# A change to a kernel

A Trainium2 kernel in Tile for eight cores. Each change is traced through the code before it is run; then its result is given, and at the end why.

## The inputs

From the reference program:

~~~python
kernel_name = 'mk_seq_postln_d1_jaxref_r8_63142f'
~~~

The reference program's inputs, by name, type and shape, before any split over the cores:

~~~text
L0_attn_x: bfloat16 [16, 512, 128]
L0_attn_Wq: bfloat16 [128, 128]
L0_attn_bq: bfloat16 [128]
L0_attn_Wk: bfloat16 [128, 128]
L0_attn_bk: bfloat16 [128]
L0_attn_Wv: bfloat16 [128, 128]
L0_attn_bv: bfloat16 [128]
L0_attn_Wo: bfloat16 [128, 128]
L0_attn_bo: bfloat16 [128]
L0_ffn_Wg: bfloat16 [128, 8]
L0_ffn_We: bfloat16 [8, 128, 128]
L0_ffn_be: bfloat16 [8, 128]
~~~

## The kernel

This version passes the check below.

~~~python
import numpy as np
import ml_dtypes
from collections import deque
from contextlib import ExitStack
import concourse.bass as bass
from concourse import mybir
BF = mybir.dt.bfloat16
F32 = mybir.dt.float32
AF = mybir.ActivationFunctionType
OP = mybir.AluOpType
AX = mybir.AxisListType
ET = mybir.EngineType
bf16 = ml_dtypes.bfloat16
def input_shard_spec():
    return {"L0_attn_x": (("core_a", "core_b", "hbm"), None, None)}
def _consts():
    c = {}
    I = np.eye(128, dtype=np.float32)
    R = np.zeros((128, 128), np.float32)
    for h in range(16):
        for d in range(8):
            if d < 4:
                R[h * 8 + d + 4, h * 8 + d] = -1.0
            else:
                R[h * 8 + d - 4, h * 8 + d] = 1.0
    C = I - 1.0 / 128
    row0 = np.zeros((128, 128), np.float32)
    row0[0] = 1.0
    c["mats"] = np.concatenate([I, R], 1).astype(bf16)
    c["mats2"] = np.concatenate([C, np.zeros((128, 8)), np.full((128, 1), 1 / 128, np.float32), row0], 1).astype(bf16)
    theta = 1250.0 ** (-2.0 * np.arange(4) / 8)
    pos = np.arange(1, 513)
    ang = theta[:, None].astype(np.float32) * pos[None, :].astype(np.float32)
    cos = np.tile(np.cos(ang), (32, 1))
    sin = np.tile(np.sin(ang), (32, 1))
    s = 1 / np.sqrt(8.0)
    cs = np.stack([cos * s, sin * s, cos, sin], 1).astype(bf16)
    c["cs"] = np.stack([cs[:, :, :256], cs[:, :, 256:]], 0)
    km = np.zeros((128, 16), np.float32)
    for p in range(128):
        km[p, p // 8] = 1
    c["km"] = km
    return c
def kernel(tc, ins, outs):
    nc = tc.nc
    K = _consts()
    x, out = ins["L0_attn_x"], outs[0]
    d_mats = nc.inline_tensor(K["mats"], name="c_mats")
    d_mats2 = nc.inline_tensor(K["mats2"], name="c_mats2")
    d_cs = nc.inline_tensor(K["cs"], name="c_cs")
    d_km = nc.inline_tensor(K["km"], name="c_km")
    W = {k: ins["L0_attn_" + k] for k in ("Wq", "Wk", "Wv", "Wo", "bq", "bk", "bv", "bo")}
    with ExitStack() as es:
        cp = es.enter_context(tc.sbuf_pool(name="const", bufs=1))
        wk = es.enter_context(tc.sbuf_pool(name="work", bufs=4))
        sm = es.enter_context(tc.sbuf_pool(name="small", bufs=5))
        pp = es.enter_context(tc.sbuf_pool(name="ptiles", bufs=20))
        M_BUFS = 3
        U = [(0, 0, (0, 1)), (0, 1, (0, 1)), (1, 0, (0, 1)), (1, 1, (0,)), (1, 1, (1,))]
        ps_s = es.enter_context(tc.psum_pool(name="ps_s", bufs=2))
        ps_o = es.enter_context(tc.psum_pool(name="ps_o", bufs=1))
        ps_m = es.enter_context(tc.psum_pool(name="ps_m", bufs=M_BUFS))
        mats = cp.tile([128, 256], BF, name="mats")
        ident, rotm = mats[:, 0:128], mats[:, 128:256]
        M = cp.tile([128, 265], BF, name="M")
        cen, row0 = M[:, 0:128], M[:, 137:265]
        xs = [cp.tile([128, 2, 128], BF, name=f"xs{u}") for u in range(4)]
        w_sb = {k: cp.tile([128, 128], BF, name="w" + k) for k in ("Wq", "Wk", "Wv", "Wo")}
        cs = [cp.tile([128, 4, 256], BF, name=f"cs{i}") for i in range(2)]
        km = cp.tile([128, 16], F32, name="km")
        we = cp.tile([128, 8, 128], BF, name="we")
        bcol = {k: cp.tile([128, 1], BF, name="c" + k) for k in ("bq", "bk", "bv", "bo")}
        beS = cp.tile([128, 2, 128], BF, name="beS")
        def ldx(eng, u):
            eng.dma_start(out=xs[u][:], in_=x[u // 2, (u % 2) * 256:(u % 2) * 256 + 256].rearrange("(t p) d -> p t d", p=128))
        def ldb(eng, k):
            eng.dma_start(out=bcol[k][:], in_=W[k].rearrange("(p o) -> p o", o=1))
        nc.sync.dma_start(out=mats[:], in_=d_mats[:, :])
        nc.scalar.dma_start(out=w_sb["Wq"][:], in_=W["Wq"][:, :])
        ldx(nc.sync, 0)
        nc.scalar.dma_start(out=w_sb["Wk"][:], in_=W["Wk"][:, :])
        ldb(nc.sync, "bq")
        ldb(nc.scalar, "bk")
        nc.scalar.preload_act_table_set("natural_log_exp_and_others")
        nc.sync.dma_start(out=cs[0][:], in_=d_cs[0])
        nc.sync.dma_start(out=km[:], in_=d_km[:, :])
        nc.sync.dma_start(out=w_sb["Wv"][:], in_=W["Wv"][:, :])
        ldx(nc.sync, 1)
        nc.sync.dma_start(out=cs[1][:], in_=d_cs[1])
        ldx(nc.sync, 2)
        ldx(nc.sync, 3)
        nc.sync.dma_start(out=M[:], in_=d_mats2[:, :])
        nc.sync.dma_start(out=M[:, 128:136], in_=ins["L0_ffn_Wg"][:, :])
        nc.sync.dma_start(out=w_sb["Wo"][:], in_=W["Wo"][:, :])
        ldb(nc.sync, "bv")
        ldb(nc.sync, "bo")
        va = [cp.tile([128, 2, 16, 9], BF, name=f"va{u}") for u in range(4)]
        kM = [cp.tile([128, 16, 256], BF, name=f"kM{u}") for u in range(4)]
        onesm = cp.tile([128, 512], BF, name="onesm")
        nc.vector.memset(onesm[:], 1.0)
        nc.gpsimd.memset(va[0][:], 1.0)
        nc.gpsimd.memzero(kM[2][:])
        nc.gpsimd.memset(va[2][:], 1.0)
        nc.gpsimd.memset(va[1][:], 1.0)
        nc.gpsimd.memzero(kM[1][:])
        nc.gpsimd.memset(va[3][:], 1.0)
        nc.gpsimd.memzero(kM[3][:])
        nc.gpsimd.dma_start(out=we[:], in_=ins["L0_ffn_We"].rearrange("e d h -> d e h"))
        nc.gpsimd.memzero(beS[:])
        for i in range(2):
            nc.gpsimd.dma_start(out=beS[8 * i:8 * i + 8, i, :], in_=ins["L0_ffn_be"][:, :])
        epsc = cp.tile([128, 2], F32, name="epsc")
        nc.vector.memset(epsc[:, 0:1], 1e-5)
        nc.vector.memset(epsc[:, 1:2], 1e-10)
        dpad = [cp.tile([128, 128], BF, name=f"dpad{i}") for i in range(5)]
        for t in dpad:
            nc.gpsimd.memzero(t[:])
        brow = cp.tile([128, 138], BF, name="brow")
        nc.gpsimd.memzero(brow[:])
        wqT = cp.tile([128, 256], BF, name="wqT")
        wkT = cp.tile([128, 256], BF, name="wkT")
        wvT = cp.tile([128, 128], BF, name="wvT")
        woM = cp.tile([128, 138], BF, name="woM")
        brot = cp.tile([128, 2], F32, name="brot")
        bres = cp.tile([128, 1], F32, name="bres")
        csg = cp.tile([128, 8], F32, name="csg")
        xT = [cp.tile([128, 256], BF, name=f"xT{u}") for u in range(4)]
        qT = [cp.tile([128, 256], BF, name=f"qT{u}") for u in range(4)]
        oT = [cp.tile([128, 128 * len(u[2])], BF, name=f"oT{i}") for i, u in enumerate(U)]
        res = [cp.tile([128, len(u[2]), 128], BF, name=f"res{i}") for i, u in enumerate(U)]
        every = [cp.tile([128, 8, 128 * len(u[2])], BF, name=f"every{i}") for i, u in enumerate(U)]
        m_live = []
        late = []
        def m_free():
            return len(m_live) < M_BUFS or not m_live[len(m_live) - M_BUFS]
        def mt(shape, dt=F32, nm="m"):
            assert m_free()
            m_live.append(True)
            return len(m_live) - 1, ps_m.tile(shape, dt, name=nm, tag="m")
        def mfree(ix):
            m_live[ix] = False
        def slots(k=1):
            while any(len(m_live) + i >= M_BUFS and m_live[len(m_live) + i - M_BUFS] for i in range(k)):
                yield
        def wprep(k, dst, n, act):
            ix, p = mt([128, 512])
            nc.tensor.matmul(p[:, :n], w_sb[k][:], mats[:, :n], start=True, stop=True)
            if act:
                nc.scalar.copy(dst[:], p[:, :n])
            else:
                nc.vector.tensor_copy(out=dst[:], in_=p[:, :n])
            mfree(ix)
        def prep_late():
            yield from slots()
            ix, p = mt([128, 512])
            nc.tensor.matmul(p[:, :137], w_sb["Wo"][:], M[:, :137], start=True, stop=True)
            nc.tensor.matmul(p[:, 256:264], onesm[:, :128], M[:, 128:136], start=True, stop=True)
            yield
            nc.vector.tensor_copy(out=woM[:, :137], in_=p[:, :137])
            nc.vector.tensor_copy(out=csg[:], in_=p[:, 256:264])
            mfree(ix)
            yield
            yield from slots()
            ix, p = mt([128, 512])
            nc.tensor.matmul(p[:1, :137], bcol["bo"][:], M[:, :137], start=True, stop=False)
            nc.tensor.matmul(p[:1, :137], bcol["bv"][:], woM[:, :137], start=False, stop=True)
            nc.tensor.matmul(p[:, 256:257], cen, bcol["bo"][:], start=True, stop=False)
            nc.tensor.matmul(p[:, 256:257], woM[:, 0:128], bcol["bv"][:], start=False, stop=True)
            yield
            nc.vector.tensor_copy(out=brow[:1, :137], in_=p[:1, :137])
            nc.vector.tensor_copy(out=bres[:], in_=p[:, 256:257])
            mfree(ix)
            late.append(True)
        def xpose_pe(w):
            ix, p = mt([128, 2, 128], BF, "mt")
            for i in range(2):
                nc.tensor.transpose(p[:, i], xs[w][:, i], ident)
            return ix, p
        def xpose_dve(w, ixp):
            ix, p = ixp
            nc.vector.tensor_copy(out=xT[w][:], in_=p[:].rearrange("a b c -> a (b c)"))
            mfree(ix)
        def rope_mm(w, src):
            ix, p = mt([128, 2, 256])
            for r in range(2):
                nc.tensor.matmul(p[:, r], src[:, r * 128:(r + 1) * 128], xT[w][:], start=True, stop=True)
            return ix, p
        def rope_dve(w, ixp, dst, bk, bi, ci):
            ix, p = ixp
            t = wk.tile([128, 2, 256], BF, name="ropet")
            for r in range(2):
                bias = bcol[bk][:] if r == 0 else brot[:, bi:bi + 1]
                nc.vector.scalar_tensor_tensor(t[:, r], p[:, r], bias, cs[w % 2][:, ci + r], op0=OP.add, op1=OP.mult)
            nc.vector.tensor_add(dst, t[:, 0], t[:, 1])
            mfree(ix)
        kk = [cp.tile([128, 256], BF, name=f"kk{w}") for w in range(4)]
        def mask(w, h):
            nc.vector.tensor_scalar(kM[w][:, h], kk[w][:], km[:, h:h + 1], None, op0=OP.mult)
        def masks(w):
            for h in range(16):
                if w == 2 and 4 <= h < 8:
                    mask(w, h)
                else:
                    nc.sync.dma_start(out=kM[w][8 * h:8 * h + 8, h], in_=kk[w][8 * h:8 * h + 8, :])
        def v_pe(w):
            ix, p = mt([128, 2, 128])
            for kb in range(2):
                nc.tensor.matmul(p[:, kb], xT[w][:, kb * 128:(kb + 1) * 128], wvT[:], start=True, stop=True)
            return ix, p
        def v_dve(w, ixp):
            ix, p = ixp
            nc.vector.tensor_copy(out=va[w][:, :, :, 0:8], in_=p[:].rearrange("p k (h d) -> p k h d", d=8))
            mfree(ix)
        def proj(w):
            yield from slots()
            a = xpose_pe(w)
            yield
            xpose_dve(w, a)
            yield
            yield from slots(2)
            pq = rope_mm(w, wqT)
            pk = rope_mm(w, wkT)
            yield
            rope_dve(w, pq, qT[w][:], "bq", 0, 0)
            rope_dve(w, pk, kk[w][:], "bk", 1, 2)
            yield
            yield from slots()
            a = v_pe(w)
            masks(w)
            yield
            v_dve(w, a)
        def post(u, tail=False):
            b, H, qts = U[u]
            nt = len(qts)
            w = b * 2 + H
            o0 = qts[0] * 128
            B = [128, nt, 8]
            po = po_t[u]
            rs = sm.tile([128, 2, 16], F32, name="rs")[:, :nt]
            nc.vector.reciprocal(rs, po[:, :, :, 8])
            on = wk.tile([128, 2, 16, 8], BF, name="on")[:, :nt]
            nc.vector.tensor_tensor(on, po[:, :, :, 0:8], rs.unsqueeze(3).to_broadcast([128, nt, 16, 8]), op=OP.mult)
            po_free.append(u)
            yield
            yield from slots()
            ix, p = mt([128, 2, 128], BF, "mt")
            for i in range(nt):
                nc.tensor.transpose(p[:, i], on[:, i].rearrange("p h d -> p (h d)"), ident)
            yield
            nc.vector.tensor_copy(out=oT[u][:], in_=p[:, :nt].rearrange("a b c -> a (b c)"))
            mfree(ix)
            yield
            xTu, oTu = xT[w][:, o0:o0 + 128 * nt], oT[u][:]
            xv = xTu.rearrange("d (p i) -> d i p", i=nt)
            ov = oTu.rearrange("d (p i) -> d i p", i=nt)
            while not late:
                yield
            yield from slots(2)
            ir, r = mt([128, nt, 256])
            for i in range(nt):
                nc.tensor.matmul(r[:, i, :137], row0, brow[:, :137], start=True, stop=False)
                nc.tensor.matmul(r[:, i, :137], xv[:, i], M[:, :137], start=False, stop=False)
                nc.tensor.matmul(r[:, i, :137], ov[:, i], woM[:, :137], start=False, stop=True)
            ix, p = mt([128, 512])
            nc.tensor.matmul(p[:, :128 * nt], cen, xTu, start=True, stop=False)
            nc.tensor.matmul(p[:, :128 * nt], woM[:, 0:128], oTu, start=False, stop=True)
            yield
            lg = sm.tile([128, 2, 8], F32, name="lg")[:, :nt]
            mean = sm.tile([128, 2], F32, name="mean")[:, :nt]
            st = sm.tile([128, 2, 6], F32, name="st")[:, :nt]
            mv = sm.tile([128, 2, 2], F32, name="mv")[:, :nt]
            for i in range(nt):
                nc.vector.bn_stats(st[:, i], r[:, i, 0:128])
            nc.vector.tensor_copy(out=mean, in_=r[:, :, 136])
            for i in range(nt):
                nc.vector.bn_aggr(mv[:, i], st[:, i])
            nc.vector.tensor_tensor(lg, csg[:].unsqueeze(1).to_broadcast(B), mean.unsqueeze(2).to_broadcast(B), op=OP.mult)
            nc.vector.tensor_tensor(lg, r[:, :, 128:136], lg, op=OP.subtract)
            mfree(ir)
            top = sm.tile([128, 2, 8], F32, name="top")[:, :nt]
            rcT = wk.tile([128, 256], BF, name="rcT")
            nc.vector.tensor_scalar(rcT[:, :128 * nt], p[:, :128 * nt], bres[:], None, op0=OP.add)
            mfree(ix)
            for i in range(nt):
                nc.vector.max(top[:, i], lg[:, i])
            rcv = rcT[:, :128 * nt].rearrange("d (p i) -> d i p", i=nt)
            yield
            yield
            lnv = sm.tile([128, 2], F32, name="lnv")[:, :nt]
            rstd = sm.tile([128, 2], F32, name="rstd")[:, :nt]
            std = sm.tile([128, 2], F32, name="std")[:, :nt]
            nc.scalar.activation(lnv, mv[:, :, 1], AF.Ln, bias=epsc[:, 0:1])
            nc.scalar.activation(rstd, lnv, AF.Exp, scale=-0.5)
            nc.scalar.activation(std, lnv, AF.Exp, scale=0.5)
            yield
            e = sm.tile([128, 2, 8], F32, name="e")[:, :nt]
            for i in range(nt):
                nc.vector.tensor_scalar(e[:, i], lg[:, i], top[:, i, 0:1], rstd[:, i:i + 1], op0=OP.subtract, op1=OP.mult)
            yield
            ee = sm.tile([128, 2, 8], F32, name="ee")[:, :nt]
            nc.scalar.activation(ee, e, AF.Exp)
            yield
            em = sm.tile([128, 2, 8], F32, name="em")[:, :nt]
            den = sm.tile([128, 2], F32, name="den")[:, :nt]
            for i in range(nt):
                nc.vector.scalar_tensor_tensor(em[:, i], lg[:, i], top[:, i, 1:2], ee[:, i], op0=OP.is_ge, op1=OP.mult)
            nc.vector.reduce_sum(den, em, axis=AX.X)
            rden = sm.tile([128, 2], F32, name="rden")[:, :nt]
            nc.vector.reciprocal(rden, den)
            disp = sm.tile([128, 2, 8], F32, name="disp")[:, :nt]
            nc.vector.tensor_tensor(disp, em, rden.unsqueeze(2).to_broadcast(B), op=OP.mult)
            dp = dpad[u]
            nc.vector.tensor_tensor(dp[:, 0:8 * nt].rearrange("p (a b) -> p a b", b=8), disp, std.unsqueeze(2).to_broadcast(B), op=OP.mult)
            prod = wk.tile([128, 2, 8, 128], BF, name="prod")
            dT = sm.tile([128, 128], BF, name="dT")
            pend = []
            def dve_prod():
                ix, p, i, eh = pend.pop(0)
                if eh < 0:
                    nc.vector.tensor_copy(out=dT[:], in_=p[:])
                elif tail and eh == 1:
                    for k in range(4):
                        nc.scalar.activation(prod[:, i, eh * 4 + k], p[:, k], AF.Copy, scale=disp[:, i, eh * 4 + k:eh * 4 + k + 1])
                else:
                    nc.vector.tensor_tensor(prod[:, i, eh * 4:eh * 4 + 4], p[:],
                                            disp[:, i, eh * 4:eh * 4 + 4].unsqueeze(2).to_broadcast([128, 4, 128]), op=OP.mult)
                mfree(ix)
            for i in range(nt):
                for eh in range(2):
                    if pend:
                        dve_prod()
                    yield from slots()
                    ix, p = mt([128, 4, 128])
                    nc.tensor.matmul(p[:], rcv[:, i], we[:, eh * 4:eh * 4 + 4], start=True, stop=True)
                    pend.append((ix, p, i, eh))
                    yield
            dve_prod()
            yield from slots()
            ix, p = mt([128, 128], BF, "mt")
            nc.tensor.transpose(p[:], dp[:], ident)
            pend.append((ix, p, 0, -1))
            yield
            dve_prod()
            yield
            yield from slots()
            ix, acc = mt([128, nt, 128])
            for i in range(nt):
                nc.tensor.matmul(acc[:, i], rcv[:, i], ident, start=True, stop=False)
                nc.tensor.matmul(acc[:, i], dT[:], beS[:, i], start=False, stop=False)
                for ex in range(8):
                    nc.tensor.matmul(acc[:, i], ident, prod[:, i, ex], start=False, stop=(ex == 7))
                if i < nt - 1:
                    yield
            yield
            st2 = sm.tile([128, 2, 6], F32, name="st2")[:, :nt]
            mv2 = sm.tile([128, 2, 2], F32, name="mv2")[:, :nt]
            for i in range(nt):
                nc.vector.bn_stats(st2[:, i], acc[:, i])
            for i in range(nt):
                nc.vector.bn_aggr(mv2[:, i], st2[:, i])
            vv = sm.tile([128, 2], F32, name="vv")[:, :nt]
            nc.vector.scalar_tensor_tensor(vv, mv[:, :, 1], 1e-5, mv2[:, :, 1], op0=OP.mult, op1=OP.add)
            yield
            yield
            nc.scalar.activation(vv, vv, AF.Ln, bias=epsc[:, 1:2])
            rstd2 = sm.tile([128, 2], F32, name="rstd2")[:, :nt]
            nc.scalar.activation(rstd2, vv, AF.Exp, scale=-0.5)
            yield
            for i in range(nt):
                nc.vector.tensor_scalar(res[u][:, i], acc[:, i], mv2[:, i, 0:1], rstd2[:, i:i + 1], op0=OP.subtract, op1=OP.mult)
            mfree(ix)
            with tc.collective(replica_groups=[list(range(8))], shared_outs=[every[u][:]], sems=1) as cc:
                (recv,) = cc.sems
                inc = cc.remote_dma_broadcast_einops(every[u][:], res[u][:].rearrange("p i d -> p (i d)"), remote_sem=recv, repeat="R p f -> S p R f")
                cc.wait_inc(recv, inc, acquire=[every[u][:]])
            if nt == 2:
                ovw = out.rearrange("(r c) (h p i) d -> c h p r (i d)", c=2, h=2, i=2)[b, H]
            else:
                ovw = out.rearrange("(r c) (t p) d -> c t p r d", c=2, p=128)[b, 2 * H + qts[0]]
            nc.sync.dma_start(out=ovw, in_=every[u][:])
        def mk(u, heads, kb):
            b, H, qts = U[u]
            qs = [q for q in qts if 2 * H + q >= kb]
            w = 128 * len(qs)
            n = 1024 // w
            return [(u, [(h, kb, i * w, w) for i, h in enumerate(heads[g:g + n])]) for g in range(0, len(heads), n)]
        lo, hi = list(range(8)), list(range(8, 16))
        S = []
        for u, hd, kbs in ((0, lo, (0, 1)), (0, hi, (0, 1)), (1, lo, (0, 1)), (2, lo, (0, 1)), (2, hi, (0, 1)),
                           (1, hi, (0, 1)), (1, lo, (2, 3)), (1, hi, (2, 3)),
                           (3, lo, (2, 0, 1)), (3, hi, (2, 0, 1)), (4, lo, (3, 0, 1, 2)), (4, hi, (3, 0, 1, 2))):
            for kb in kbs:
                S += mk(u, hd, kb)
        pts = {}
        blk = {}
        po_t = {}
        done_g = set()
        cnt_u = {u: 16 * len(U[u][2]) for u in range(len(U))}
        def emit_scores(n):
            u, s = S[n]
            b, H, qts = U[u]
            sc = ps_s.tile([128, 1024], F32, name="sc")
            q1 = (qts[-1] + 1) * 128
            for h, kb, c0, w in s:
                nc.tensor.matmul(sc[:, c0:c0 + w], kM[b * 2 + kb // 2][:, h, (kb % 2) * 128:(kb % 2) * 128 + 128],
                                 qT[b * 2 + H][:, q1 - w:q1], start=True, stop=True)
            return sc
        def emit_exp(n, sc):
            u, s = S[n]
            b, H, qts = U[u]
            pt = pp.tile([128, 1024], BF, name="pt")
            nc.scalar.activation(pt[:], sc[:], AF.Exp)
            pts[n] = pt
            kb, w = s[0][1], s[0][3]
            q0 = qts[-1] + 1 - w // 128
            for h, _, c0, _ in s:
                for j in range(w // 128):
                    blk[(u, q0 + j, h, kb)] = (n, c0 + 128 * j)
            if 2 * H + q0 == kb:
                v = pt[:].rearrange("p (c x) -> p c x", x=w)[:, :, 0:128]
                nc.gpsimd.affine_select(out=v, in_=v, pattern=[[0, 1024 // w], [1, 128]], compare_op=OP.is_ge,
                                        fill=0.0, base=0, channel_multiplier=-1)
            out_g = []
            for h, _, _, _ in s:
                for q in qts:
                    if (u, q, h) not in done_g and all((u, q, h, k) in blk for k in range(2 * H + q + 1)):
                        done_g.add((u, q, h))
                        out_g.append((u, q, h))
            return out_g
        def emit_pv(g):
            u, q, h = g
            b, H, qts = U[u]
            if u not in po_t:
                po_t[u] = ps_o.tile([128, len(qts), 16, 9], F32, name="po")
            po = po_t[u]
            kbs = sorted(range(2 * H + q + 1), key=lambda k: blk[(u, q, h, k)][0])
            for j, kb in enumerate(kbs):
                n, c0 = blk[(u, q, h, kb)]
                nc.tensor.matmul(po[:, q - qts[0], h, :], pts[n][:, c0:c0 + 128], va[b * 2 + kb // 2][:, kb % 2, h, :],
                                 start=(j == 0), stop=(j == len(kbs) - 1))
            cnt_u[u] -= 1
            if cnt_u[u] == 0:
                gens.append(post(u, tail=(u == len(U) - 1)))
            return len(kbs)
        po_free = []
        gens = []
        def advance():
            for g in list(gens):
                try:
                    next(g)
                except StopIteration:
                    gens.remove(g)
        with tc.manual_schedule(engines={ET.PE, ET.Activation, ET.DVE}):
            ix, p = mt([128, 512])
            for _ in range(5):
                nc.tensor.matmul(p[:], onesm[:, :128], onesm[:], start=True, stop=True)
            mfree(ix)
            wprep("Wq", wqT, 256, True)
            a = xpose_pe(0)
            xpose_dve(0, a)
            wprep("Wk", wkT, 256, True)
            ix, p = mt([128, 512])
            nc.tensor.matmul(p[:, 0:1], rotm, bcol["bq"][:], start=True, stop=True)
            nc.tensor.matmul(p[:, 1:2], rotm, bcol["bk"][:], start=True, stop=True)
            nc.vector.tensor_copy(out=brot[:], in_=p[:, :2])
            mfree(ix)
            iq, pq = rope_mm(0, wqT)
            pk = rope_mm(0, wkT)
            tq = wk.tile([128, 2, 256], BF, name="tq")
            for r in range(2):
                bias = bcol["bq"][:] if r == 0 else brot[:, 0:1]
                nc.scalar.activation(tq[:, r], pq[:, r], AF.Identity, bias=bias)
            mfree(iq)
            rope_dve(0, pk, kk[0][:], "bk", 1, 2)
            nc.vector.tensor_tensor(tq[:], tq[:], cs[0][:, 0:2], op=OP.mult)
            nc.vector.tensor_add(qT[0][:], tq[:, 0], tq[:, 1])
            for h in (0, 1, 2):
                mask(0, h)
            nc.scalar.activation(kM[0][:, 3], kk[0][:], AF.Copy, scale=km[:, 3:4])
            scs = {0: emit_scores(0)}
            for h in (4, 5, 6, 7):
                mask(0, h)
            wprep("Wv", wvT, 128, False)
            scs[1] = emit_scores(1)
            v_dve(0, v_pe(0))
            for h in range(8, 16):
                mask(0, h)
            pg = {w: proj(w) for w in (2, 1, 3)}
            gens.append(pg[2])
            starts = {1: pg[1], 3: prep_late(), 9: pg[3]}
            def require(n):
                u, s = S[n]
                b, H, qts = U[u]
                for w in {b * 2 + H} | {b * 2 + e[1] // 2 for e in s}:
                    while w in pg and (pg[w] in gens or pg[w] in starts.values()):
                        if pg[w] not in gens:
                            gens.append(pg[w])
                            for k in [k for k, v in starts.items() if v is pg[w]]:
                                del starts[k]
                        advance()
            N = len(S)
            pvq = deque()
            last_u = None
            for n in range(N):
                new = emit_exp(n, scs.pop(n))
                if n + 1 < N and n + 1 not in scs:
                    require(n + 1)
                    scs[n + 1] = emit_scores(n + 1)
                advance()
                if n in starts:
                    gens.append(starts.pop(n))
                cnt = 0
                while pvq and pvq[0][0] <= n - 1 and cnt < 14:
                    u = pvq[0][1][0]
                    if u not in po_t and po_t and len(po_free) < len(po_t):
                        break
                    cnt += emit_pv(pvq.popleft()[1])
                for g in new:
                    pvq.append((n, g))
            while pvq or gens:
                while pvq:
                    u = pvq[0][1][0]
                    if u not in po_t and po_t and len(po_free) < len(po_t):
                        break
                    emit_pv(pvq.popleft()[1])
                advance()
~~~

## The check

Each version is built for the chip and then run in the instruction-level simulator with its race detector on. The run must end, and the outputs must be finite and agree with the reference within bounds. A version can fail by a data race, a semaphore race, a deadlock, NaN or inf, wrong values, a read of memory that it has not written, or a refusal by the build. The simulator fills memory that was never written with NaN and refuses most reads of bytes that still belong to an earlier tile. Tile gives a tile its slot at its first write; tiles of one tag take their slots in the order in which the code first writes them, while other ready work may be reordered; a deadlock over slots is found when the kernel is built.

## Change 1, to the kernel above

~~~diff
--- before.py
+++ after.py
@@ -52,7 +52,7 @@
     W = {k: ins["L0_attn_" + k] for k in ("Wq", "Wk", "Wv", "Wo", "bq", "bk", "bv", "bo")}
     with ExitStack() as es:
         cp = es.enter_context(tc.sbuf_pool(name="const", bufs=1))
-        wk = es.enter_context(tc.sbuf_pool(name="work", bufs=4))
+        wk = es.enter_context(tc.sbuf_pool(name="work", bufs=5))
         sm = es.enter_context(tc.sbuf_pool(name="small", bufs=5))
         pp = es.enter_context(tc.sbuf_pool(name="ptiles", bufs=20))
         M_BUFS = 3
@@ -96,22 +96,21 @@
         ldb(nc.sync, "bo")
         va = [cp.tile([128, 2, 16, 9], BF, name=f"va{u}") for u in range(4)]
         kM = [cp.tile([128, 16, 256], BF, name=f"kM{u}") for u in range(4)]
+        epsc = cp.tile([128, 2], F32, name="epsc")
         onesm = cp.tile([128, 512], BF, name="onesm")
         nc.vector.memset(onesm[:], 1.0)
+        nc.vector.memset(epsc[:, 0:1], 1e-5)
+        nc.vector.memset(epsc[:, 1:2], 1e-10)
+        for u in (2, 1, 3):
+            nc.vector.memset(kM[u][:], 0.0)
         nc.gpsimd.memset(va[0][:], 1.0)
-        nc.gpsimd.memzero(kM[2][:])
         nc.gpsimd.memset(va[2][:], 1.0)
         nc.gpsimd.memset(va[1][:], 1.0)
-        nc.gpsimd.memzero(kM[1][:])
         nc.gpsimd.memset(va[3][:], 1.0)
-        nc.gpsimd.memzero(kM[3][:])
         nc.gpsimd.dma_start(out=we[:], in_=ins["L0_ffn_We"].rearrange("e d h -> d e h"))
         nc.gpsimd.memzero(beS[:])
         for i in range(2):
             nc.gpsimd.dma_start(out=beS[8 * i:8 * i + 8, i, :], in_=ins["L0_ffn_be"][:, :])
-        epsc = cp.tile([128, 2], F32, name="epsc")
-        nc.vector.memset(epsc[:, 0:1], 1e-5)
-        nc.vector.memset(epsc[:, 1:2], 1e-10)
         dpad = [cp.tile([128, 128], BF, name=f"dpad{i}") for i in range(5)]
         for t in dpad:
             nc.gpsimd.memzero(t[:])
@@ -131,6 +130,8 @@
         every = [cp.tile([128, 8, 128 * len(u[2])], BF, name=f"every{i}") for i, u in enumerate(U)]
         m_live = []
         late = []
+        have = {('q', 0), ('k', 0)}
+        stats_done = set()
         def m_free():
             return len(m_live) < M_BUFS or not m_live[len(m_live) - M_BUFS]
         def mt(shape, dt=F32, nm="m"):
@@ -139,9 +140,6 @@
             return len(m_live) - 1, ps_m.tile(shape, dt, name=nm, tag="m")
         def mfree(ix):
             m_live[ix] = False
-        def slots(k=1):
-            while any(len(m_live) + i >= M_BUFS and m_live[len(m_live) + i - M_BUFS] for i in range(k)):
-                yield
         def wprep(k, dst, n, act):
             ix, p = mt([128, 512])
             nc.tensor.matmul(p[:, :n], w_sb[k][:], mats[:, :n], start=True, stop=True)
@@ -151,22 +149,21 @@
                 nc.vector.tensor_copy(out=dst[:], in_=p[:, :n])
             mfree(ix)
         def prep_late():
-            yield from slots()
+            yield "PE", 0.15, 1
             ix, p = mt([128, 512])
             nc.tensor.matmul(p[:, :137], w_sb["Wo"][:], M[:, :137], start=True, stop=True)
             nc.tensor.matmul(p[:, 256:264], onesm[:, :128], M[:, 128:136], start=True, stop=True)
-            yield
+            yield "DVE", 0.3, 0
             nc.vector.tensor_copy(out=woM[:, :137], in_=p[:, :137])
             nc.vector.tensor_copy(out=csg[:], in_=p[:, 256:264])
             mfree(ix)
-            yield
-            yield from slots()
+            yield "PE", 0.25, 1
             ix, p = mt([128, 512])
             nc.tensor.matmul(p[:1, :137], bcol["bo"][:], M[:, :137], start=True, stop=False)
             nc.tensor.matmul(p[:1, :137], bcol["bv"][:], woM[:, :137], start=False, stop=True)
             nc.tensor.matmul(p[:, 256:257], cen, bcol["bo"][:], start=True, stop=False)
             nc.tensor.matmul(p[:, 256:257], woM[:, 0:128], bcol["bv"][:], start=False, stop=True)
-            yield
+            yield "DVE", 0.3, 0
             nc.vector.tensor_copy(out=brow[:1, :137], in_=p[:1, :137])
             nc.vector.tensor_copy(out=bres[:], in_=p[:, 256:257])
             mfree(ix)
@@ -211,24 +208,36 @@
             ix, p = ixp
             nc.vector.tensor_copy(out=va[w][:, :, :, 0:8], in_=p[:].rearrange("p k (h d) -> p k h d", d=8))
             mfree(ix)
+        def proj_x(w):
+            yield "PE", 0.14, 1
+            a = xpose_pe(w)
+            yield "DVE", 0.2, 0
+            xpose_dve(w, a)
+        def proj_q(w):
+            yield "PE", 0.27, 1
+            pq = rope_mm(w, wqT)
+            yield "DVE", 1.1, 0
+            rope_dve(w, pq, qT[w][:], "bq", 0, 0)
+            have.add(("q", w))
+        def proj_k(w):
+            yield "PE", 0.27, 1
+            pk = rope_mm(w, wkT)
+            yield "DVE", 1.1 + (0.8 if w == 2 else 0), 0
+            rope_dve(w, pk, kk[w][:], "bk", 1, 2)
+            masks(w)
+            have.add(("k", w))
+            yield "PE", 0.14, 1
+            a = v_pe(w)
+            yield "DVE", 0.33, 0
+            v_dve(w, a)
         def proj(w):
-            yield from slots()
-            a = xpose_pe(w)
-            yield
-            xpose_dve(w, a)
-            yield
-            yield from slots(2)
-            pq = rope_mm(w, wqT)
-            pk = rope_mm(w, wkT)
-            yield
-            rope_dve(w, pq, qT[w][:], "bq", 0, 0)
-            rope_dve(w, pk, kk[w][:], "bk", 1, 2)
-            yield
-            yield from slots()
-            a = v_pe(w)
-            masks(w)
-            yield
-            v_dve(w, a)
+            yield from proj_x(w)
+            if w == 1:
+                yield from proj_q(w)
+                yield from proj_k(w)
+            else:
+                yield from proj_k(w)
+                yield from proj_q(w)
         def post(u, tail=False):
             b, H, qts = U[u]
             nt = len(qts)
@@ -236,26 +245,23 @@
             o0 = qts[0] * 128
             B = [128, nt, 8]
             po = po_t[u]
+            yield "DVE", 0.3 + 0.16 * nt, 0
             rs = sm.tile([128, 2, 16], F32, name="rs")[:, :nt]
             nc.vector.reciprocal(rs, po[:, :, :, 8])
             on = wk.tile([128, 2, 16, 8], BF, name="on")[:, :nt]
             nc.vector.tensor_tensor(on, po[:, :, :, 0:8], rs.unsqueeze(3).to_broadcast([128, nt, 16, 8]), op=OP.mult)
             po_free.append(u)
-            yield
-            yield from slots()
+            yield "PE", 0.07 * nt, 1
             ix, p = mt([128, 2, 128], BF, "mt")
             for i in range(nt):
                 nc.tensor.transpose(p[:, i], on[:, i].rearrange("p h d -> p (h d)"), ident)
-            yield
+            yield "DVE", 0.07 + 0.07 * nt, 0
             nc.vector.tensor_copy(out=oT[u][:], in_=p[:, :nt].rearrange("a b c -> a (b c)"))
             mfree(ix)
-            yield
             xTu, oTu = xT[w][:, o0:o0 + 128 * nt], oT[u][:]
             xv = xTu.rearrange("d (p i) -> d i p", i=nt)
             ov = oTu.rearrange("d (p i) -> d i p", i=nt)
-            while not late:
-                yield
-            yield from slots(2)
+            yield "PE", 0.35 * nt, 2, late
             ir, r = mt([128, nt, 256])
             for i in range(nt):
                 nc.tensor.matmul(r[:, i, :137], row0, brow[:, :137], start=True, stop=False)
@@ -264,7 +270,7 @@
             ix, p = mt([128, 512])
             nc.tensor.matmul(p[:, :128 * nt], cen, xTu, start=True, stop=False)
             nc.tensor.matmul(p[:, :128 * nt], woM[:, 0:128], oTu, start=False, stop=True)
-            yield
+            yield "DVE", 0.55 + 0.35 * nt, 0
             lg = sm.tile([128, 2, 8], F32, name="lg")[:, :nt]
             mean = sm.tile([128, 2], F32, name="mean")[:, :nt]
             st = sm.tile([128, 2, 6], F32, name="st")[:, :nt]
@@ -277,6 +283,8 @@
             nc.vector.tensor_tensor(lg, csg[:].unsqueeze(1).to_broadcast(B), mean.unsqueeze(2).to_broadcast(B), op=OP.mult)
             nc.vector.tensor_tensor(lg, r[:, :, 128:136], lg, op=OP.subtract)
             mfree(ir)
+            stats_done.add(u)
+            yield "DVE", 0.15 + 0.2 * nt, 0
             top = sm.tile([128, 2, 8], F32, name="top")[:, :nt]
             rcT = wk.tile([128, 256], BF, name="rcT")
             nc.vector.tensor_scalar(rcT[:, :128 * nt], p[:, :128 * nt], bres[:], None, op0=OP.add)
@@ -284,22 +292,21 @@
             for i in range(nt):
                 nc.vector.max(top[:, i], lg[:, i])
             rcv = rcT[:, :128 * nt].rearrange("d (p i) -> d i p", i=nt)
-            yield
-            yield
+            yield "ACT", 0.53, 0
             lnv = sm.tile([128, 2], F32, name="lnv")[:, :nt]
             rstd = sm.tile([128, 2], F32, name="rstd")[:, :nt]
             std = sm.tile([128, 2], F32, name="std")[:, :nt]
             nc.scalar.activation(lnv, mv[:, :, 1], AF.Ln, bias=epsc[:, 0:1])
             nc.scalar.activation(rstd, lnv, AF.Exp, scale=-0.5)
             nc.scalar.activation(std, lnv, AF.Exp, scale=0.5)
-            yield
+            yield "DVE", 0.1 + 0.2 * nt, 0
             e = sm.tile([128, 2, 8], F32, name="e")[:, :nt]
             for i in range(nt):
                 nc.vector.tensor_scalar(e[:, i], lg[:, i], top[:, i, 0:1], rstd[:, i:i + 1], op0=OP.subtract, op1=OP.mult)
-            yield
+            yield "ACT", 0.11, 0
             ee = sm.tile([128, 2, 8], F32, name="ee")[:, :nt]
             nc.scalar.activation(ee, e, AF.Exp)
-            yield
+            yield "DVE", 0.95 + 0.14 * nt, 0
             em = sm.tile([128, 2, 8], F32, name="em")[:, :nt]
             den = sm.tile([128, 2], F32, name="den")[:, :nt]
             for i in range(nt):
@@ -325,33 +332,34 @@
                     nc.vector.tensor_tensor(prod[:, i, eh * 4:eh * 4 + 4], p[:],
                                             disp[:, i, eh * 4:eh * 4 + 4].unsqueeze(2).to_broadcast([128, 4, 128]), op=OP.mult)
                 mfree(ix)
-            for i in range(nt):
-                for eh in range(2):
-                    if pend:
-                        dve_prod()
-                    yield from slots()
-                    ix, p = mt([128, 4, 128])
-                    nc.tensor.matmul(p[:], rcv[:, i], we[:, eh * 4:eh * 4 + 4], start=True, stop=True)
-                    pend.append((ix, p, i, eh))
-                    yield
-            dve_prod()
-            yield from slots()
-            ix, p = mt([128, 128], BF, "mt")
-            nc.tensor.transpose(p[:], dp[:], ident)
-            pend.append((ix, p, 0, -1))
-            yield
-            dve_prod()
-            yield
-            yield from slots()
+            blocks = [(i, eh) for i in range(nt) for eh in range(2)]
+            for j, (i, eh) in enumerate(blocks):
+                yield "PE", 0.27 + 0.07 * (j == 0), 1 + (j == 0)
+                ix, p = mt([128, 4, 128])
+                nc.tensor.matmul(p[:], rcv[:, i], we[:, eh * 4:eh * 4 + 4], start=True, stop=True)
+                pend.append((ix, p, i, eh))
+                if j == 0:
+                    ix, p = mt([128, 128], BF, "mt")
+                    nc.tensor.transpose(p[:], dp[:], ident)
+                    pend.append((ix, p, 0, -1))
+                    yield "DVE", 0.6, 0
+                    dve_prod()
+                    yield "DVE", 0.13, 0
+                    dve_prod()
+                elif tail and eh == 1:
+                    yield "ACT", 1.0, 0
+                    dve_prod()
+                else:
+                    yield "DVE", 0.6, 0
+                    dve_prod()
+            yield "PE", 0.68 * nt, 1
             ix, acc = mt([128, nt, 128])
             for i in range(nt):
                 nc.tensor.matmul(acc[:, i], rcv[:, i], ident, start=True, stop=False)
                 nc.tensor.matmul(acc[:, i], dT[:], beS[:, i], start=False, stop=False)
                 for ex in range(8):
                     nc.tensor.matmul(acc[:, i], ident, prod[:, i, ex], start=False, stop=(ex == 7))
-                if i < nt - 1:
-                    yield
-            yield
+            yield "DVE", 0.35 + 0.28 * nt, 0
             st2 = sm.tile([128, 2, 6], F32, name="st2")[:, :nt]
             mv2 = sm.tile([128, 2, 2], F32, name="mv2")[:, :nt]
             for i in range(nt):
@@ -360,12 +368,11 @@
                 nc.vector.bn_aggr(mv2[:, i], st2[:, i])
             vv = sm.tile([128, 2], F32, name="vv")[:, :nt]
             nc.vector.scalar_tensor_tensor(vv, mv[:, :, 1], 1e-5, mv2[:, :, 1], op0=OP.mult, op1=OP.add)
-            yield
-            yield
+            yield "ACT", 0.43, 0
             nc.scalar.activation(vv, vv, AF.Ln, bias=epsc[:, 1:2])
             rstd2 = sm.tile([128, 2], F32, name="rstd2")[:, :nt]
             nc.scalar.activation(rstd2, vv, AF.Exp, scale=-0.5)
-            yield
+            yield "DVE", 0.32 * nt, 0
             for i in range(nt):
                 nc.vector.tensor_scalar(res[u][:, i], acc[:, i], mv2[:, i, 0:1], rstd2[:, i:i + 1], op0=OP.subtract, op1=OP.mult)
             mfree(ix)
@@ -427,7 +434,7 @@
                         done_g.add((u, q, h))
                         out_g.append((u, q, h))
             return out_g
-        def emit_pv(g):
+        def emit_pv(g, pe_end):
             u, q, h = g
             b, H, qts = U[u]
             if u not in po_t:
@@ -440,16 +447,12 @@
                                  start=(j == 0), stop=(j == len(kbs) - 1))
             cnt_u[u] -= 1
             if cnt_u[u] == 0:
-                gens.append(post(u, tail=(u == len(U) - 1)))
+                add_gen(post(u, tail=(u == len(U) - 1)), 3 + u if u < len(U) - 1 else 1, pe_end + 0.2, late_gate=True)
             return len(kbs)
         po_free = []
         gens = []
-        def advance():
-            for g in list(gens):
-                try:
-                    next(g)
-                except StopIteration:
-                    gens.remove(g)
+        def add_gen(g, prio, ready, late_gate=False):
+            gens.append([prio, ready, next(g), g])
         with tc.manual_schedule(engines={ET.PE, ET.Activation, ET.DVE}):
             ix, p = mt([128, 512])
             for _ in range(5):
@@ -466,6 +469,10 @@
             mfree(ix)
             iq, pq = rope_mm(0, wqT)
             pk = rope_mm(0, wkT)
+            ix, p = mt([128, 512])
+            for _ in range(5):
+                nc.tensor.matmul(p[:], onesm[:, :128], onesm[:], start=True, stop=True)
+            mfree(ix)
             tq = wk.tile([128, 2, 256], BF, name="tq")
             for r in range(2):
                 bias = bcol["bq"][:] if r == 0 else brot[:, 0:1]
@@ -485,42 +492,112 @@
             v_dve(0, v_pe(0))
             for h in range(8, 16):
                 mask(0, h)
-            pg = {w: proj(w) for w in (2, 1, 3)}
-            gens.append(pg[2])
-            starts = {1: pg[1], 3: prep_late(), 9: pg[3]}
-            def require(n):
-                u, s = S[n]
-                b, H, qts = U[u]
-                for w in {b * 2 + H} | {b * 2 + e[1] // 2 for e in s}:
-                    while w in pg and (pg[w] in gens or pg[w] in starts.values()):
-                        if pg[w] not in gens:
-                            gens.append(pg[w])
-                            for k in [k for k, v in starts.items() if v is pg[w]]:
-                                del starts[k]
-                        advance()
             N = len(S)
+            LAT = 0.22
+            clk = {"PE": 1.7, "ACT": 0.0, "DVE": 3.0}
+            pool_clk = 0.0
+            sc_done = {0: 0.0, 1: 0.9}
+            exp_end = {}
+            m_time = {}
+            nexp, nsc = 0, 2
             pvq = deque()
-            last_u = None
-            for n in range(N):
-                new = emit_exp(n, scs.pop(n))
-                if n + 1 < N and n + 1 not in scs:
-                    require(n + 1)
-                    scs[n + 1] = emit_scores(n + 1)
-                advance()
-                if n in starts:
-                    gens.append(starts.pop(n))
-                cnt = 0
-                while pvq and pvq[0][0] <= n - 1 and cnt < 14:
-                    u = pvq[0][1][0]
-                    if u not in po_t and po_t and len(po_free) < len(po_t):
-                        break
-                    cnt += emit_pv(pvq.popleft()[1])
-                for g in new:
-                    pvq.append((n, g))
-            while pvq or gens:
-                while pvq:
-                    u = pvq[0][1][0]
-                    if u not in po_t and po_t and len(po_free) < len(po_t):
-                        break
-                    emit_pv(pvq.popleft()[1])
-                advance()
+            pv_ready = {}
+            po_time = 0.0
+            add_gen(proj(1), 0, 0.0)
+            pending = [(0.6, 0, proj(2)), (4.0, 2, prep_late()), (9.0, 2, proj(3))]
+            def slot_time(k):
+                t = 0.0
+                for i in range(k):
+                    j = len(m_live) + i - M_BUFS
+                    if j >= 0:
+                        if m_live[j]:
+                            return None
+                        t = max(t, m_time.get(j, 0.0))
+                return t
+            while nexp < N or pvq or gens or pending:
+                for p_ in list(pending):
+                    if p_[0] <= max(clk["ACT"], clk["DVE"]):
+                        pending.remove(p_)
+                        add_gen(p_[2], p_[1], p_[0])
+                if not gens and not pvq and nexp >= N and pending:
+                    p_ = pending.pop(0)
+                    add_gen(p_[2], p_[1], p_[0])
+                cand = []
+                sc_t = None
+                if nsc < N:
+                    u, st_ = S[nsc]
+                    need = {("q", U[u][0] * 2 + U[u][1])} | {("k", U[u][0] * 2 + e[1] // 2) for e in st_}
+                    if need <= have and nsc - 2 in exp_end:
+                        sc_t = max(clk["PE"], exp_end[nsc - 2] + LAT)
+                        cand.append((sc_t, 0, "sc", None))
+                if nexp < N and nexp in sc_done:
+                    cand.append((max(clk["ACT"], sc_done[nexp] + LAT), 2, "exp", None))
+                if pvq:
+                    g = pvq[0]
+                    if g[0] in po_t or not po_t or len(po_free) == len(po_t):
+                        t = max(clk["PE"], pv_ready[g] + LAT, po_time + LAT if g[0] not in po_t else 0.0)
+                        if sc_t is None or t + 0.1 <= sc_t + 0.15:
+                            cand.append((t, 2, "pv", None))
+                for i, (prio, ready, req, g) in enumerate(gens):
+                    eng, dur, k = req[:3]
+                    if len(req) > 3 and not req[3]:
+                        continue
+                    t = max(clk[eng], ready)
+                    if k:
+                        ts = slot_time(k)
+                        if ts is None:
+                            continue
+                        t = max(t, ts + LAT)
+                    if eng == "PE" and sc_t is not None and t + dur > max(sc_t, clk["PE"]) + 0.2 and t + 0.01 >= sc_t - dur:
+                        continue
+                    cand.append((t, 1 + prio * 0.5 if eng != "ACT" else 1, "gen", i))
+                if not cand and pending:
+                    p_ = pending.pop(0)
+                    add_gen(p_[2], p_[1], p_[0])
+                    continue
+                assert cand, (nsc, nexp, [(g_[0], g_[2]) for g_ in gens], pvq, m_live[-4:], po_free, list(po_t), have)
+                t, _, kind, i = min(cand, key=lambda c: (round(c[0], 2), c[1]))
+                if kind == "sc":
+                    scs[nsc] = emit_scores(nsc)
+                    clk["PE"] = t + 0.54
+                    sc_done[nsc] = clk["PE"]
+                    nsc += 1
+                elif kind == "exp":
+                    new = emit_exp(nexp, scs.pop(nexp))
+                    clk["ACT"] = t + 0.904
+                    exp_end[nexp] = clk["ACT"]
+                    u, st_ = S[nexp]
+                    kb, w = st_[0][1], st_[0][3]
+                    rdy = clk["ACT"]
+                    if 2 * U[u][1] + U[u][2][-1] + 1 - w // 128 == kb:
+                        pool_clk = max(pool_clk, rdy + LAT) + (1.03 if w == 128 else 0.58)
+                        rdy = pool_clk
+                    for g in new:
+                        pvq.append(g)
+                        pv_ready[g] = max([rdy] + [pv_ready.get(("b",) + (g[0], g[1], g[2]), 0.0)])
+                    for h, _, _, _ in st_:
+                        for q in U[u][2]:
+                            pv_ready[("b", u, q, h)] = max(rdy, pv_ready.get(("b", u, q, h), 0.0))
+                    nexp += 1
+                elif kind == "pv":
+                    g = pvq.popleft()
+                    d = 0.027 * (2 * U[g[0]][1] + g[1] + 1)
+                    clk["PE"] = t + d
+                    emit_pv(g, clk["PE"])
+                else:
+                    prio, ready, req, g = gens[i]
+                    eng, dur = req[:2]
+                    clk[eng] = t + dur
+                    n_po = len(po_free)
+                    live = [j for j, x_ in enumerate(m_live) if x_]
+                    try:
+                        req = next(g)
+                        gens[i][1] = clk[eng] + (LAT if req[0] != eng or eng == "ACT" else 0.0)
+                        gens[i][2] = req
+                    except StopIteration:
+                        gens.pop(i)
+                    for j in live:
+                        if not m_live[j]:
+                            m_time[j] = clk[eng]
+                    if len(po_free) > n_po:
+                        po_time = clk[eng]
~~~

### Trace

1. Hunks in order.
- `wk` bufs 4 to 5: tags ropet, on, rcT, prod, tq.
- `epsc` moves up; the zeroing of `kM[2]`, `kM[1]`, `kM[3]` moves from GpSimd to VectorE memsets.
- `have` and `stats_done` are new sets; `slots` is removed.
- `prep_late`, `proj` and `post` now yield (engine, duration, slots) requests; `proj` splits into x, q and k parts.
- `post` does the `dp` transpose after block 0 and issues both `acc` halves in one piece.
- `emit_pv` takes `pe_end`; `add_gen` replaces `advance`.
- Five more warm-up matmuls go into a new "m" tile.
- The main loop becomes a simulated-clock list scheduler over "sc", "exp", "pv" and "gen".

2. Space. One more `wk` buffer costs 1024 (ropet) + 512 (on) + 512 (rcT) + 4096 (prod) + 1024 (tq) = 7168 bytes per partition. The large parts are about 40 KiB for ptiles, 32 KiB for kM, 16 KiB for `every` and 35 KiB for `wk`, so the sum stays far below roughly 208 KiB. PSUM pools do not change: 4 + 1 + 3 banks.

3. Zeroing. Is any `kM` byte read before it is written? The memset covers 1, 2 and 3 whole. `kM[0]` gets heads 0–2, 3 on ScalarE, 4–7 and 8–15, all 16. The diagonal DMAs in `masks` write the same tiles after the memsets, so tile dependencies order them. `epsc` is written in both columns before the activations. A bf16 memset in SBUF is an ordinary VectorE operation.

4. Prologue slots. "m" indices: warm-up 0, Wq 1, transpose 2, Wk 3, brot 4, iq 5, pk 6, new warm-up 7, Wv 8, v 9. Index 7 needs 4 free, and `mfree(ix)` after brot does that. Index 8 needs 5, freed by `mfree(iq)`; 9 needs 6, freed in `rope_dve`. Tile 7 is written by TensorE alone and read by nobody. Its asserts hold.

5. Generator protocol. `add_gen` runs `next(g)` up to the first yield. In `post` that only reads `po_t[u]`, already set by `emit_pv`. Requests have three or four entries and `req[:3]` accepts both. The fourth, `late`, is the list itself, so it turns true when `prep_late` appends. `prep_late` is pending at 4.0 and is released by the clocks, or by the `not cand and pending` arm.

6. "m" slots in the main loop. `slot_time(k)` returns None while index len+i-3 is live, so every `mt` assert is met. Could holders wait for each other? `r` and `p` are freed by DVE requests with k = 0; block tiles by DVE or ACT requests with k = 0; `acc` by DVE, ACT, DVE, all k = 0. No holder asks for a slot before releasing, except `r` with `p`, and block 0 with its pair, each asked for together (k = 2); block 0's pair is drained before the next block. Emission order is therefore itself a workable order for this tag.

7. `pend` by hand. With nt = 2, j = 0 pushes (0,0) and the transpose; two `dve_prod` calls pop both in order. j = 1, 2, 3 each push and pop one. With tail, nt = 1, j = 1 pops eh = 1 under an ACT request, matching the scalar branch. `dp` is written in the step before the blocks, `dT` before `acc`, and all eight `prod` slices before `acc`.

8. Does a PV matmul get emitted before `v_dve` fills `va`, leaving the ones from the memset? The PV candidate has no test for v. `proj(2)` and `proj(3)` run k, v, then q; scores 10 (unit 2) and 26 (unit 3) need `("q", 2)` and `("q", 3)`, which come after v. `proj(1)` runs q, k, v and adds `("k", 1)` before v. Its va is first read by unit 1 once kb = 2 exists, which is exp 20. `proj(1)` starts at 0.0 with priority 0, and its v matmul lasts 0.14, small enough to fit the PE gap of about 0.36 (0.904 of exp less 0.54 of scores). It is emitted around trip 8, some ten exps early. The gap closes by order of emission, though only the model's clocks enforce it.

9. Score gating. Score n requires exp n-2 emitted, matching two `ps_s` buffers. Needed q and k are in `have` only after their writers are emitted. For n = 2, exp 0 is in `exp_end` after its trip; for n = 39, exp 37. Good.

10. `ps_o` has one buffer. A new unit's PV needs `len(po_free) == len(po_t)`, and `po_free.append(u)` follows the last read of po. PV order is FIFO: units 0, 2, 1, 3, 4. Unit 2 completes by exp 15, unit 1 begins after 20, so no earlier unit is left behind.

11. ptiles: 20 buffers and no test in the "exp" candidate. This is the serious suspicion: could exp n+20 sit on ScalarE while the PV that frees its slot lies later on TensorE behind a score that needs that exp? S has 40 entries: unit 0 is 0–5, unit 1 lo 6–9, unit 2 is 10–15, unit 1 hi 16–19, then 20–22, 23–25, 26–31, 32–39. The tightest hold is pt 6, read by unit 1 lo, whose q = 1 completes at exp 22; pt 26 may want its slot. Score 28 is the first behind exp 26. Lo q = 1 is ready about 1.25 after exp 22 ends, thus during exp 24. A PV of four matmuls costs 0.108, and the gap takes three or four per period, so heads 0–3 go out by about exp 25, before score 28. Heads 4–7, freeing pt 7 for exp 27, follow a period later, before score 29. If any free slot serves, pts 10–15 are also done.

12. Does post work steal that PE gap? PV has key 2, a post request at least 2.5 (1.5 for the last), so PV wins ties. PE requests of 0.7 and 1.36 fail `t + dur > max(sc_t, clk["PE"]) + 0.2` in the steady state and are put off, so posts pile up toward the end. All five can then be open: each takes one tile per tag, and `wk` and `sm` both have 5. That closes the slot question for on, rcT, prod, rs, mv and the rest.

13. Loop end. Once nsc reaches 40, `sc_t` is None, the postponed PE requests run, and PV is unrestricted. Some generator always has k = 0 or free slots, so `assert cand` holds. Every post reaches its collective; the order is the same on all cores since the program is one.

14. Weighing. Values, bias folding and flags are unchanged; only order moves. The riskiest spots are pt reuse around exp 26 and v for unit 1, the first closed by PV priority and the FIFO count, the second by `add_gen(proj(1), 0, 0.0)`. The forecast is a pass, with a remaining chance of a slot deadlock.

Verdict before the run: it passes the check (chance of passing: 85 in 100).

### Result

The version passed the check.

## Why change 1 passed

A near version deadlocked:

~~~text
concourse.bass_interp.DeadlockException: Deadlock detected!
Tile rcT_1371 (needed by I-1372, InstTensorScalarPtr from kernel.py::290) is waiting for a slot of tag 'rcT' (without tag= or offset=, a tile's tag is its name) of pool 'work' (bufs=4); all of that tag's slots are held by rcT_1109, rcT_1185, rcT_1272, rcT_1299.
Tile mt_1386 (needed by I-1387, InstMatmult from kernel.py::343) is waiting for a slot of tag 'm' of pool 'ps_m' (bufs=3); all of that tag's slots are held by m_1327, m_1375, m_1384.
If the tiles on a line above must be live at the same time, raise bufs= for their tag or give some of them another tag.
[cut]
~~~

From that version to this one:

~~~diff
--- before.py
+++ after.py
@@ -53,5 +53,5 @@
     with ExitStack() as es:
         cp = es.enter_context(tc.sbuf_pool(name="const", bufs=1))
-        wk = es.enter_context(tc.sbuf_pool(name="work", bufs=4))
+        wk = es.enter_context(tc.sbuf_pool(name="work", bufs=5))
         sm = es.enter_context(tc.sbuf_pool(name="small", bufs=5))
         pp = es.enter_context(tc.sbuf_pool(name="ptiles", bufs=20))
~~~

The risky place is the number of `post` generators open together. `rcT` comes from `wk` and is last read as `rcv[:, i]` by the `acc` matmuls at the end of a post. The scheduler can put long PE requests off, so several posts can reach `rcT` before any reaches its `acc`. `U` has five units and each post writes one `rcT`, so at most five are live. `bufs=5` covers them whatever order the clocks choose.

The near version differs only in `bufs=4`. Its message says rcT_1371 waits while four `rcT` tiles hold every slot, and that mt_1386 waits for an "m" slot. A likely cycle is this. The fifth post's rcT write is also the read that frees its `p`, probably one of the three held "m" tiles. The earlier posts' `acc` matmuls, which would free an `rcT`, stand later in PE order than the matmul waiting for that "m" slot. `slot_time` tests only the "m" tag, so no line of the scheduler guards `rcT`; the buffer count does.

The rule comes from the message: tiles live together need a slot each. The kernel before the change had 4 buffers and passed; there `advance` stepped every open post once per trip, likely letting early posts finish sooner.

On a chip. No chip run of this version is shown, and a pass in the simulator leaves that open.

The trace in hindsight. Step 12 decides it: "each takes one tile per tag, and `wk` and `sm` both have 5", although step 14 ranks other places as riskiest.

False in step 12: "a post request at least 2.5 (1.5 for the last)". An ACT request of any post gets key 1, by `if eng != "ACT" else 1`. The keys given are right for PE and DVE requests, so the step's point about the PE gap stands.

False in step 13: "PV is unrestricted". The test `g[0] in po_t or not po_t or len(po_free) == len(po_t)` still applies after the last score and can hold PV back.

Steps 8, 11 and 12 estimate the scheduler's clock by hand ("around trip 8", "by about exp 25"). The pass settles the doubts on `pt` reuse and on `va` for unit 1 for this schedule, in the simulator.

To carry over. When a change lets several generators run unevenly under a fixed instruction order, count for each tag how many of its tiles can be live at once and compare with `bufs=`, including tags that the scheduler's own slot test does not track.
